# A change to a kernel

A Trainium2 kernel in raw Bass. Each change is traced through the code before it is run; then its result is given, and at the end why.

## The inputs

From the reference program:

~~~python
kernel_name = 'mk_prb_d2_jaxref_r8_b79b87'
~~~

The reference program's inputs, by name, type and shape:

~~~text
L0_attn_x: float32 [2, 2048, 256]
L0_attn_norm1_w: float32 [256]
L0_attn_wq: float32 [256, 128]
L0_attn_wk: float32 [256, 128]
L0_attn_wv: float32 [256, 256]
L0_attn_gk_w1: float32 [256, 16]
L0_attn_gk_w2: float32 [16, 128]
L0_attn_gk_b: float32 [128]
L0_attn_wg: float32 [256, 256]
L0_attn_gnorm_w: float32 [32]
L0_attn_wo: float32 [256, 256]
L0_attn_ffn_norm_w: float32 [256]
L0_attn_w_gate: float32 [256, 704]
L0_attn_w_up: float32 [256, 704]
L0_attn_w_down: float32 [704, 256]
L0_ffn_gate_w: float32 [14, 256]
L0_ffn_cls_w: float32 [14, 256]
L0_ffn_extra_scale: float32 [14]
L0_ffn_extra_bias: float32 [14]
L0_ffn_wg: float32 [14, 176, 256]
L0_ffn_wu: float32 [14, 176, 256]
L0_ffn_wd: float32 [14, 256, 176]
L0_ffn_sg: float32 [352, 256]
L0_ffn_su: float32 [352, 256]
L0_ffn_sd: float32 [256, 352]
L1_attn_norm_w: float32 [256]
L1_attn_in_proj_w: float32 [6448, 256]
L1_attn_conv_w: float32 [3072, 4]
L1_attn_conv_b: float32 [3072]
L1_attn_dt_bias: float32 [48]
L1_attn_A_log: float32 [48]
L1_attn_D_param: float32 [48]
L1_attn_inner_norm_w: float32 [3072]
L1_attn_out_proj_w: float32 [256, 3072]
L1_attn_conv_state: float32 [1, 3072, 3]
L1_attn_ssm_state: float32 [1, 48, 128, 64]
L1_ffn_router_w: float32 [256, 16]
L1_ffn_gate_w: float32 [16, 256, 96]
L1_ffn_up_w: float32 [16, 256, 96]
L1_ffn_down_w: float32 [16, 96, 256]
~~~

## The kernel

This version passes the check below. Parts that the changes do not touch are left out, as marked.

~~~python
from contextlib import ExitStack
import concourse.bass as bass
from concourse import mybir
F32 = mybir.dt.float32
F32R = mybir.dt.float32r
U32 = mybir.dt.uint32
I32 = mybir.dt.int32
ACT = mybir.ActivationFunctionType
ALU = mybir.AluOpType
AX = mybir.AxisListType
P = 128
B, T, D = 2, 2048, 256
KD = D // P
TS = 512
NS = T // TS
NJ = TS // P
# ... lines 17 to 20 left out
E0, NE = 14, 16
IN0, SH0, IN1 = 176, 352, 96
NB, NB1 = 80, 48
HM, PH, NST = 48, 64, 128
# ... lines 25 to 63 left out
    act.activation(out, x, ACT.Ln, bias=eps).then_inc(ph[name + "_ln"], 1)
    need(act, ph, **{name + "_ln": 1})
    act.activation(out, out, ACT.Exp, scale=-0.5).then_inc(ph[name], 1)
def program(nc, xT, table, gla_w, gla_wo, wbc, moe0, ffn0, moe1, mamba, a_dram, outT):
    ctx = ExitStack()
    with ctx:
# ... lines 70 to 73 left out
        bank = ctx.enter_context(nc.psum_tensor("bank", [P, 8, TS], F32))
        tab = sb("tab", [P, TABLE_W])
        def col(name):
            a, b = _cols[name]
            return tab[:, a:b]
# ... lines 79 to 84 left out
        down_drams = (nc.dram_tensor("down0_scratch", (2, IN0 // 2, E0, D), F32, kind="Internal").ap(),
                      nc.dram_tensor("down1_scratch", (IN1, NE, D), F32, kind="Internal").ap())
# ... lines 87 to 98 left out
        ea_drams = tuple(nc.dram_tensor(f"ea_scratch{b}", (HM, T), F32, kind="Internal").ap() for b in range(B))
        dec_dram = nc.dram_tensor("dec_scratch", (B * NS * HM * NJ,), F32, kind="Internal").ap()
        f_dram = nc.dram_tensor("f_scratch", (B * NS, 2, P, KD, TS), F32, kind="Internal").ap()
        ffn_dram = nc.dram_tensor("ffn_split", (ffn0.shape[0] + -(-SH0 // P), P, 2 * MLP_W), F32, kind="Internal").ap()
        acc_dram = nc.dram_tensor("acc_scratch", (B, P, KD, T), F32, kind="Internal").ap()
# ... lines 104 to 113 left out
        st = {n: sb(n, shape) for n, shape in (
            ("b_tok", [P, B * T // P, NST]),
            ("c_feat", [P, B * T]),
            ("cb", [P, B * T // P, P]),
            ("a_tok", [P, B * T // P, HM]),
            ("w_tok", [P, B * T // P, HM]))}
# ... lines 120 to 167 left out
    dve.tensor_scalar(out["expert"], numbers[:, 0], float(E - 1), 0.0, ALU.min, ALU.add).then_inc(p, 1)
# ... lines 169 to 180 left out
    dve.tensor_copy(out["place"], found[:]).then_inc(p, 1)
PLACE_OPS = 30
def layer0(nc, pool, bank, xT, gla_w, gla_wo, ffn0, m_dram, ffn_dram, wi_dram, wo_dram, acc_dram, moe0, moe1, down_drams, rows_dram,
           sorted_dram, disp, swdge, col, colk):
    G = B * NS
# ... lines 186 to 188 left out
    NG = G * NJ
    MLP, RF = MLP_W, 3
    with ExitStack() as own:
        def sb(name, shape, dt=F32):
            return own.enter_context(nc.sbuf_tensor("l0_" + name, shape, dt))
# ... lines 194 to 196 left out
        small = sb("small", [P, 2])
        x = sb("x", [P, KD, TS])
        zeros = sb("zeros", [P, D])
        ph = Phase(nc, pool)
# ... lines 201 to 222 left out
        xc, sq = sb("xc", [P, KD, TS]), sb("sq", [P, KD, TS])
        ln = sb("ln", [P, 2, TS])
        r2 = sb("r2", [P, TS])
        xn = sb("xn", [P, 3, KD, TS])
        base = sb("base", [P, 3, KD, TS])
        h = sb("h", [P, KD, TS])
        h_hi, h_lo = sb("h_hi", [P, KD, TS], F32R), sb("h_lo", [P, KD, TS], F32R)
        rt = router_tiles(sb, "rt0_")
        v = sb("v", [P, 2, NJ, D])
        sgate = sb("sgate", [P, 2, KD, TS])
        g_l, g_m, cum, rest, eb, enb = (sb(n, [P, TS]) for n in ("g_l", "g_m", "cum", "rest", "eb", "enb"))
# ... lines 234 to 239 left out
        one_all, pick_all, comb_all = (sb(n, [P, NG, E0]) for n in ("one_all", "pick_all", "comb_all"))
# ... lines 241 to 245 left out
        x_tok = xo[:].rearrange("p k t -> p (k t)").rearrange("p (j d) -> p j d", d=D)
        og_hi, og_lo = sb("og_hi", [P, KD, TS], F32R), sb("og_lo", [P, KD, TS], F32R)
        y = sb("y", [P, KD, TS])
        f_hi, f_lo = sb("f_hi0", [P, KD, TS], F32R), sb("f_lo0", [P, KD, TS], F32R)
# ... lines 250 to 253 left out
        ph = Phase(nc, pool)
# ... lines 255 to 257 left out
        def done(eng, name, g, per=1):
            if g >= 0:
                eng.wait_ge(ph[name], (g + 1) * per)
        def has(g):
            return 0 <= g < G
        def both(a):
            return a.unsqueeze(1).broadcast_to([P, KD, TS])
# ... lines 265 to 268 left out
        def at(g):
            return g // NS, slice(g % NS * TS, (g % NS + 1) * TS)
# ... lines 271 to 282 left out
        BEATS = range(-1, G + 2)
# ... lines 284 to 526 left out
                def variance(a):
                    done(pe, "sq", a)
                    for k in range(KD):
                        i = pe.matmul(bank[:, 2, :], col("mean"), sq[:, k, :], start=k == 0, stop=k == KD - 1)
                    i.then_inc(ph["var"], 1)
# ... lines 532 to 777 left out
                        pl.tensor_tensor(base[:, a % 3], x[:], xn[:, a % 3], ALU.add).then_inc(ph["base"], 1)
# ... lines 779 to 840 left out
                    dve.tensor_tensor(xn[:, a % 3], xc[:], both(ln[:, 1, :]), ALU.mult).then_inc(ph["xn"], 1)
# ... lines 842 to 854 left out
                    dve.tensor_tensor(f_lo[:], y[:], f_hi[:].bitcast(F32), ALU.subtract).then_inc(ph["f_lo"], 1)
                def wide(t):
                    return t.broadcast_to([P, NJ, E0])
# ... lines 858 to 860 left out
                    dve.scalar_tensor_tensor(rt["one"][:, :, 0:E0], rt["gate"][:], 1.0, lg[:, :, E0:2 * E0],
                                             ALU.add, ALU.mult).then_inc(ph["gated"], 1)
                    done(dve, "gated", a)
                    dve.scalar_tensor_tensor(rt["lg"][:, :, 0:E0], rt["one"][:, :, 0:E0], 0.5, lg[:, :, 0:E0],
                                             ALU.mult, ALU.mult).then_inc(ph["lg"], 1)
# ... lines 866 to 871 left out
                    dve.tensor_tensor(rt["sh"][:, :, 0:E0], rt["bi"][:, :, 0:E0], wide(rt["m"][:, :, 0:1]), ALU.subtract)\
# ... lines 873 to 879 left out
                    dve.tensor_tensor(rt["pr"][:, :, 0:E0], rt["ex"][:, :, 0:E0], wide(rt["m"][:, :, 2:3]), ALU.mult)\
# ... lines 881 to 884 left out
                    dve.tensor_tensor(rt["sh"][:, :, 0:E0], rt["pr"][:, :, 0:E0],
                                      col("scale0").unsqueeze(1).broadcast_to([P, NJ, E0]), ALU.mult).then_inc(ph["scaled"], 1)
# ... lines 887 to 901 left out
                    dve.tensor_tensor(pick, pick, one, ALU.add).then_inc(ph["pick"], 1)
                    done(dve, "pick", a)
                    done(dve, "scaled", a)
                    dve.scalar_tensor_tensor(comb, rt["sh"][:, :, 0:E0], 1.0, pick, ALU.add, ALU.mult).then_inc(ph["comb"], 1)
# ... lines 906 to 982 left out
                    dve.tensor_tensor(base[:, c % 3], bank[:, 0:2, :], base[:, c % 3], ALU.add).then_inc(ph["acc"], 1)
                def centre(a):
                    done(dve, "mean", a)
                    dve.tensor_tensor(xc[:], x[:], both(bank[:, 2, :]), ALU.subtract).then_inc(ph["xc"], 1)
# ... lines 987 to 1061 left out
def experts(nc, pool, bank, moe0, down_dram, sorted_dram, out_dram, disp, swdge, col):
# ... lines 1063 to 1065 left out
    with ExitStack() as own:
# ... lines 1067 to 1114 left out
        with ExitStack() as blocks:
# ... lines 1116 to 1121 left out
            XT, UG, HT, OUT = 0, 2, 4, 6
            ph = Phase(nc, pool)
            def done(eng, name, n):
                if n >= 0:
                    eng.wait_ge(ph[name], n + 1)
            def has(n):
                return 0 <= n < NB
# ... lines 1129 to 1131 left out
            with nc.Block(no_gpsimd_drain=True) as block:
# ... lines 1133 to 1150 left out
                def _(pe):
# ... lines 1152 to 1188 left out
                    for k in BEATS:
# ... lines 1190 to 1193 left out
                        if has(k + 1):
                            _, v = nc.values_load_multi_w_load_instructions(disp["expert"][0:1, k + 1:k + 2],
# ... lines 1196 to 1202 left out
                def _(act):
# ... lines 1204 to 1232 left out
                def _(dve):
# ... lines 1234 to 1257 left out
def front(nc, pool, bank, wbc, acc_dram, rows_out, sorted_dram, f_dram, a_drams, ea_drams, dec_dram, disp, disp1, swdge,
          st, x_all, col, colk):
    G = B * NS
    NG = NS * NJ
    with ExitStack() as own:
        def sb(name, shape, dt=F32):
            return own.enter_context(nc.sbuf_tensor("fr_" + name, shape, dt))
        w_hi, w_lo = sb("bc_hi", [P, KD, D], F32R), sb("bc_lo", [P, KD, D], F32R)
        neg_a, small = sb("neg_a", [HM, 2]), sb("small", [P, 1])
        zeros = sb("zeros", [P, D])
        ph = Phase(nc, pool)
        with nc.sbuf_tensor("fr_bc_raw", [P, KD, D], F32) as w_raw, nc.Block(no_gpsimd_drain=True) as block:
            @block.sync
            def _(sp):
# ... lines 1272 to 1274 left out
            def _(act):
                act.activation(neg_a[:, 0:1], col("A_log")[0:HM], ACT.Exp).then_inc(ph["exp"], 1)
            @block.vector
            def _(dve):
# ... lines 1279 to 1287 left out
        RA = 3
        acc = sb("acc", [P, RA, KD, TS])
        ring = sb("ring", [P, 2, NJ, 2, D])
        z = sb("z", [P, NJ, D])
        xc, sq = sb("xc", [P, KD, TS]), sb("sq", [P, KD, TS])
        ln = sb("ln", [P, 2, TS])
        xn = sb("xn", [P, 2, KD, TS])
        hm = sb("hm", [P, KD, TS])
        f_hi, f_lo = sb("f_hi", [P, KD, TS], F32R), sb("f_lo", [P, KD, TS], F32R)
        b_feat = sb("b_feat", [P, TS])
        q = sb("dt_q", [HM, 12, TS])
        absz, ez, u, lnu, d, corr, ru, mx, dt, adt, a_log, rest = (q[:, i, :] for i in range(12))
        ends = sb("dt_ends", [HM, NJ])
        rt = router_tiles(sb, "rt_")
        one_all, pick_all, comb_all = (sb(n, [P, G * NJ, NE]) for n in ("one_all", "pick_all", "comb_all"))
        count, numbers, found = sb("count", [P, 5, NE]), sb("numbers", [P, 2, NB1]), sb("found", [P, 2, NG])
        ph = Phase(nc, pool)
        def done(eng, name, g, per=1):
            if g >= 0:
                eng.wait_ge(ph[name], (g + 1) * per)
        def has(g):
            return 0 <= g < G
        def at(g):
            return g // NS, slice(g % NS * TS, (g % NS + 1) * TS)
        def both(t):
            return t.unsqueeze(1).broadcast_to([P, KD, TS])
        def groups(g):
            return slice(g * NJ, (g + 1) * NJ)
# ... lines 1316 to 1324 stand in the diff
                def fetch(g):
                    bb, ts = at(g)
                    if g >= RA:
                        sp.wait_ge(ph[f"kept{g % RA}"], g // RA * 16)
                    sp.dma_start(acc[:, g % RA], acc_dram[bb, :, :, ts]).then_inc(ph[f"acc{g % RA}"], 16)
                fetch(0)
                n = sorted_dram.shape[0] // 4
                for i in range(4):
# ... lines 1333 to 1351 stand in the diff
                done(sp, "a_out", G - 1, 48)
                for r in range(RA):
                    sp.wait_ge(ph[f"kept{r}"], ((G - 1 - r) // RA + 1) * 16)
# ... lines 1355 to 1361 stand in the diff
                            i = pe.transpose(bank[:, k, j * P:(j + 1) * P], z[:, j, k * P:(k + 1) * P], col("ident"))
                    i.then_inc(ph["turned"], 1)
                def steps(c):
                    done(pe, "hm", c, KD)
                    done(pe, "mx", c - 1)
                    done(pe, "absz", c - 1)
                    for k in range(KD):
                        i = pe.matmul(bank[0:HM, 6, :], colk("wdt")[:, k, :], hm[:, k, :], start=k == 0, stop=k == KD - 1)
                    i.then_inc(ph["dt_ps"], 1)
                def logits(c):
# ... lines 1372 to 1377 left out
                    i.then_inc(ph["logits"], 1)
                def mean(a):
# ... lines 1380 to 1383 left out
                    i.then_inc(ph["mean"], 1)
                def variance(a):
                    done(pe, "sq", a)
                    for k in range(KD):
                        i = pe.matmul(bank[:, 2, :], col("mean"), sq[:, k, :], start=k == 0, stop=k == KD - 1)
                    i.then_inc(ph["var"], 1)
                def project(c):
                    done(pe, "f_lo", c)
                    done(pe, "cb", c - 1)
                    done(pe, "c_feat", c - 1)
                    for m in range(2):
                        for k in range(KD):
                            cs = slice(m * P, m * P + P)
                            i = mm3(pe, bank[:, 4 + m, :], (w_hi[:, k, cs], w_lo[:, k, cs]),
# ... lines 1398 to 1404 stand in the diff
                            i = pe.transpose(bank[:, j // 2, o:o + P], xn[:, c % 2, k, j * P:(j + 1) * P], col("ident"))
                    i.then_inc(ph["xt"], 1)
# ... lines 1407 to 1414 stand in the diff
                def scores(c):
                    done(pe, "c_feat", c)
                    for j in range(NJ):
                        o = c * TS + j * P
                        i = pe.matmul(bank[:, 4, j * P:(j + 1) * P], b_feat[:, j * P:(j + 1) * P],
                                      st["c_feat"][:, o:o + P], start=True, stop=True)
                    i.then_inc(ph["cb_ps"], 1)
                def tokens(c):
                    done(pe, "wend", c)
                    done(pe, "lg", min(c + 1, G - 1))
                    for m, src in ((0, a_log), (1, rest)):
                        for j in range(NJ):
                            o = 64 + (m * NJ + j) * HM
                            i = pe.transpose(bank[:, 3, o:o + HM], src[:, j * P:(j + 1) * P], col("ident")[0:HM, 0:HM])
                    i.then_inc(ph["at_ps"], 1)
                def ranks(bb):
                    done(pe, "comb", (bb + 1) * NS - 1)
                    done(pe, "b_tok", (bb + 1) * NS - 1)
                    n = NG * NE
                    pick = pick_all[:, bb * NG:(bb + 1) * NG, :].rearrange("p g e -> p (g e)")
# ... lines 1435 to 1441 stand in the diff
                        steps(c)
# ... lines 1443 to 1470 stand in the diff
                            n = a * NJ + j
                            act.wait_ge(swdge[f"in{a % 2}{j}"], (a // 2 + 1) * 32)
                            act.activation(z[:, j], ring[:, a % 2, j, 0, :], ACT.Copy, scale=disp["weight"][:, 0, n:n + 1])\
# ... lines 1474 to 1483 stand in the diff
                        done(act, "at_ps", c - 1)
                        for m, n in ((0, "a_tok"), (1, "w_tok")):
# ... lines 1486 to 1513 stand in the diff
                        done(act, "bt_ps", c)
                        act.activation(st["b_tok"][:, groups(c), :].rearrange("p j n -> p (j n)"), bank[:, 7, :], ACT.Copy)\
                            .then_inc(ph["b_tok"], 1)
# ... lines 1517 to 1523 stand in the diff
            def _(pl):
                def gather(g):
                    done(pl, "z", g - 2, NJ)
                    for j in range(NJ):
                        n = g * NJ + j
                        if j >= 2:
                            pl.wait_ge(swdge[f"in{g % 2}{j - 2}"], (g // 2 + 1) * 32)
                        for c in range(2):
                            pl.indirect_dma_start(ring[:, g % 2, j, c, :], None, rows_out[:],
                                                  bass.IndirectOffsetOnAxis(ap=disp["place"][:, c, n:n + 1], axis=0))\
# ... lines 1534 to 1546 stand in the diff
                        done(pl, "x_tok", NS - 1)
                        for n in range(*SCATTER[k]):
                            for i in range(2):
                                m = 2 * n + i
                                if m >= 4:
                                    pl.wait_ge(swdge[f"sent0{m % 4}"], m // 4 * 16)
                                pl.indirect_dma_start(sorted_dram[:], bass.IndirectOffsetOnAxis(ap=disp1["place"][:, i, n:n + 1], axis=0),
                                                      x_all[:, n, :], None).then_inc(swdge[f"sent0{m % 4}"], 16)
# ... lines 1555 to 1561 stand in the diff
                            done(dve, "first", n)
# ... lines 1563 to 1656 stand in the diff
                    bb = routed(k + 1)
                    if bb is not None:
                        done(dve, "ranks", bb)
                        js = slice(bb * NG, (bb + 1) * NG)
                        spare = ring[:].rearrange("p a j c d -> p (a j c d)") if bb else \
# ... lines 1662 to 1669 left out
def experts1(nc, pool, bank, moe1, down_dram, sorted_dram, rows_out, acc_dram, disp1, swdge, x_all, col):
    G = B * NS
    NI = moe1.shape[0]
    GU, HH, Q = 2 * IN1, IN1, 8
    N = B * NB1
    NG = NS * NJ
    with ExitStack() as own:
# ... lines 1677 to 1681 left out
        with ExitStack() as setup:
# ... lines 1683 to 1691 left out
            def place(i):
# ... lines 1693 to 1695 left out
            with nc.Block(no_gpsimd_drain=True) as block:
                @block.sync
                def _(sp):
                    sp.wait_ge(swdge["ordered1"], NI * 16)
                    for h in range(2):
                        sp.dma_start(wd_raw[:, half(h)], down_dram[:, half(h)]).then_inc(ph[f"down{h}"], 16)
                        for i in range(h * RG // 2, (h + 1) * RG // 2):
                            sp.dma_start(place(i), moe1[i, :, 0:2 * KD * P]).then_inc(ph[f"raw{i}"], 16)
                    for i in range(RG, NI):
                        if (i - RG) % 4 == 0:
                            sp.wait_ge(ph["down_low"], (i - RG) // 4 + 1)
                        sp.dma_start(place(i), moe1[i, :, 0:2 * KD * P]).then_inc(ph[f"raw{i}"], 16)
                @block.scalar
                def _(act):
                    for i in range(NI):
                        if i in (0, RG // 2):
                            h = i // (RG // 2)
                            act.wait_ge(ph[f"down{h}"], 16)
                            act.activation(wd_hi[:, half(h)], wd_raw[:, half(h)], ACT.Copy).then_inc(ph["down_high"], 1)
                        act.wait_ge(ph[f"raw{i}"], 16)
                        for k in range(KD):
                            act.activation(columns(gu_hi, i, k), tile_of(i, k), ACT.Copy).then_inc(ph["high"], 1)
                @block.vector
                def _(dve):
# ... lines 1720 to 1735 left out
        acc = sb("acc", [P, 2, KD, TS])
        ring = x_all[:, 0:4 * NJ, :].rearrange("p (a j c) d -> p a j c d", a=2, c=2)
        z = x_all[:, 4 * NJ:5 * NJ, :]
        IN, UG, HT, OUT, SUM = 0, 2, 4, 5, 6
        ph = Phase(nc, pool)
        def done(eng, name, n, per=1):
            if n >= 0:
                eng.wait_ge(ph[name], (n + 1) * per)
        def has(n):
            return 0 <= n < N
        def rows(n):
            return slice(n * P, (n + 1) * P)
        def at(g):
            return g // NS, slice(g % NS * TS, (g % NS + 1) * TS)
        FIRST, EVERY = NB1 + 12, 8
        BEATS = range(-2, N + 3)
        def sent(eng, b):
            for r in range(4):
                eng.wait_ge(swdge[f"sent{b}{r}"], NG // 2 * 16)
# ... lines 1755 to 1757 left out
        with nc.Block(no_gpsimd_drain=True) as block:
            @block.sync
            def _(sp):
                def fetch(g):
                    bb, ts = at(g)
                    if g >= 2:
                        sp.wait_ge(ph[f"kept{g % 2}"], g // 2 * 16)
                    sp.dma_start(acc[:, g % 2], acc_dram[bb, :, :, ts]).then_inc(ph[f"acc{g % 2}"], 16)
                def keep(g):
                    bb, ts = at(g)
                    done(sp, "sum", g)
                    sp.dma_start(acc_dram[bb, :, :, ts], acc[:, g % 2]).then_inc(ph[f"kept{g % 2}"], 16)
# ... lines 1770 to 1789 left out
                    if g + 2 < G:
                        fetch(g + 2)
                for r in range(2):
# ... lines 1793 to 1799 stand in the diff
                    for k in range(KD):
                        i = pe.transpose(bank[:, IN + n % 2, k * P:(k + 1) * P], x[:, n % RX, k * P:(k + 1) * P], col("ident"))
                    i.then_inc(ph["xt"], 1)
# ... lines 1803 to 1828 left out
                def rows_turned(g):
# ... lines 1830 to 1834 left out
                    i.then_inc(ph["turned"], 1)
                for k in BEATS:
                    if has(k + 2):
# ... lines 1838 to 1847 stand in the diff
                        down(k - 2)
                    if slice_of(k - 1) is not None:
                        rows_turned(slice_of(k - 1))
# ... lines 1851 to 1853 left out
            def _(act):
# ... lines 1855 to 1859 left out
                def tanh(n):
                    done(act, "gu", n)
                    done(act, "gated", n - 2)
                    act.activation(th[:, n % 2], bank[:, UG + n % 2, 0:HH], ACT.Tanh, scale=0.5).then_inc(ph["th"], 1)
                def hidden_high(n):
                    done(act, "ht", n)
                    done(act, "out", n - 2)
                    act.activation(h_hi[:, n % 2], bank[0:HH, HT, 0:P], ACT.Copy, scale=0.5).then_inc(ph["h_hi"], 1)
                def out(n):
# ... lines 1869 to 1871 left out
                    act.activation(y[:, n % RO], bank[:, OUT, 0:D], ACT.Copy).then_inc(ph["y"], 1)
# ... lines 1873 to 1893 left out
            def _(pl):
# ... lines 1895 to 1918 left out
            def _(dve):
                def low(n):
                    done(dve, "x_hi", n)
                    dve.tensor_tensor(x_lo[:, n % 2].rearrange("p k t -> p (k t)"), bank[:, IN + n % 2, 0:D],
                                      x_hi[:, n % 2].rearrange("p k t -> p (k t)").bitcast(F32), ALU.subtract).then_inc(ph["x_lo"], 1)
# ... lines 1924 to 1960 left out
    t = {n: sb(tag + n, [P, NJ, NE]) for n in ("lg", "sh", "ex", "pr", "bi", "pick", "one")}
# ... lines 1962 to 1967 left out
def ssm(nc, pool, bank, m_dram, wi_dram, wo_dram, a_drams, ea_drams, dec_dram, acc_dram, f_dram, outT, st, vec_dram, swdge, col):
    with ExitStack() as own:
        def sb(name, shape, dt=F32):
            return own.enter_context(nc.sbuf_tensor(name, shape, dt))
        b_tok, c_feat, cb, a_tok, w_tok = (st[n] for n in ("b_tok", "c_feat", "cb", "a_tok", "w_tok"))
        G = B * NS
        N, R, HALF = G * NCT, 3, NCT // 2
# ... lines 1975 to 1977 left out
        ea = sb("ea", [P, R, TS])
# ... lines 1979 to 1988 left out
        x_tok, xd = sb("x_tok", [P, NJ, P]), sb("xd", [P, NJ, P])
# ... lines 1990 to 1995 left out
        acc = sb("acc", [P, KD, TS])
        X, Z, XT, INTRA, INTER, UPD, OUT = 1, 0, 2, 3, 4, 5, 6
        ph = Phase(nc, pool)
        def done(eng, name, g, per=1):
            if g >= 0:
                eng.wait_ge(ph[name], (g + 1) * per)
        def landed(eng, name, g, per=16):
            eng.wait_ge(ph[f"{name}{g % R}"], (g // R + 1) * per)
        def has(g):
            return 0 <= g < N
# ... lines 2006 to 2011 left out
        BEATS = range(N + 6)
# ... lines 2013 to 2082 left out
                def project(g, dst, m, name):
                    s = g // NCT
                    if g % NCT == 0:
                        pe.wait_ge(ph[f"f{s % 2}"], (s // 2 + 1) * 32)
                    for k in range(KD):
                        a = (2 * k + m) * P
                        i = mm3(pe, bank[:, dst, :], (wi[:, g % R, a:a + P], wi[:, g % R, MP_IN + a:MP_IN + a + P]),
                                (f[:, s % 2, 0, k, :], f[:, s % 2, 1, k, :]), k == 0, k == KD - 1)
                    i.then_inc(ph[name], 1)
# ... lines 2092 to 2100 left out
                def update(g):
                    done(pe, "xd", g)
                    done(pe, "state", g - 1, NJ)
                    for j in range(NJ):
                        i = pe.matmul(bank[:, UPD, chunk(j)], b_tok[:, g // NCT * NJ + j, :], xd[:, j, :],
                                      start=True, stop=True)
                    i.then_inc(ph["u"], 1)
# ... lines 2108 to 2355 left out
                    dve.tensor_tensor(o, o, yr[:].unsqueeze(1).broadcast_to([P, KD, TS]), ALU.mult).then_inc(ph["scaled"], 1)
# ... lines 2357 to 2386 left out
        a0, _ = _cols[name]
# ... lines 2388 to 2433 left out
    for routed, shared, down in (("wg", "sg", False), ("wu", "su", False), ("wd", "sd", True)):
# ... lines 2435 to 2460 left out
~~~

## The check

Each version is built for the chip and then run in the instruction-level simulator with its race detector on. The run must end, and the outputs must be finite and agree with the reference within bounds. A version can fail by a data race, a semaphore race, a deadlock, NaN or inf, wrong values, a read of memory that it has not written, or a refusal by the build. The simulator fills memory that was never written with NaN and refuses most reads of bytes that still belong to an earlier tile. The race detector takes semaphore waits and drains, with what follows from them, as order. Queue order serves between TensorE's matmuls and transposes, except in the row-tile case below; on another engine it does not order a compute instruction's write after an earlier compute instruction's read, whatever the distance. It also counts as data races, when nothing orders them, two engines on one PSUM bank and 32-partition quadrant, reads included; two matmuls from different row tiles of one tiling mode into one bank and quadrant; and two Pool instructions in which different Q7 cores both read or both write the same 16 partitions, the cores being counted from each operand's start partition. A wait on an engine's compute instruction covers its earlier compute instructions. Most reads of SBUF or PSUM bytes last written under another tensor's name are refused, padding included.

## Change 1, to the kernel above

~~~diff
--- before.py
+++ after.py
@@ -1316,9 +1316,9 @@
         def wide(t):
             return t.broadcast_to([P, NJ, NE])
         def routed(k):
-            return (k - 1) // NS - 1 if k > 1 and (k - 1) % NS == 0 else None
-        BEATS = range(G + 2)
-        SCATTER = {NS + 2: (0, 5), NS + 3: (5, 10), NS + 4: (10, NG)}
+            return (k - 2) // NS - 1 if k > 2 and (k - 2) % NS == 0 else None
+        BEATS = range(G + 3)
+        SCATTER = {NS + 3: (0, 5), NS + 4: (5, 10), NS + 5: (10, NG)}
         with nc.Block(no_gpsimd_drain=True) as block:
             @block.sync
             def _(sp):
@@ -1333,19 +1333,21 @@
                     sp.dma_start(sorted_dram[i * n:(i + 1) * n].rearrange("(p r) d -> p r d", p=P),
                                  zeros[:].unsqueeze(1).broadcast_to([P, n // P, D])).then_inc(ph["cleared"], 16)
                 for k in BEATS:
-                    a, c = k, k - 1
+                    a, b, c = k, k - 1, k - 2
                     if has(a + 1):
                         fetch(a + 1)
+                    if has(b):
+                        bb, ts = at(b)
+                        done(sp, "base", b)
+                        sp.dma_start(acc_dram[bb, :, :, ts], acc[:, b % RA]).then_inc(ph[f"kept{b % RA}"], 16)
+                        done(sp, "f_lo", b)
+                        sp.dma_start(f_dram[b, 0], f_hi[:].bitcast(F32)).then_inc(ph["f_kept"], 16)
+                        sp.dma_start(f_dram[b, 1], f_lo[:].bitcast(F32)).then_inc(ph["f_kept"], 16)
                     if has(c):
                         bb, ts = at(c)
-                        done(sp, "base", c)
-                        sp.dma_start(acc_dram[bb, :, :, ts], acc[:, c % RA]).then_inc(ph[f"kept{c % RA}"], 16)
-                        done(sp, "f_lo", c)
-                        sp.dma_start(f_dram[c, 0], f_hi[:].bitcast(F32)).then_inc(ph["f_kept"], 16)
-                        sp.dma_start(f_dram[c, 1], f_lo[:].bitcast(F32)).then_inc(ph["f_kept"], 16)
                         done(sp, "ea", c)
                         sp.dma_start(a_drams[bb][:, ts], a_log).then_inc(ph["a_out"], 16)
-                        sp.dma_start(ea_drams[bb][:, ts], absz).then_inc(ph["a_out"], 16)
+                        sp.dma_start(ea_drams[bb][:, ts], ru).then_inc(ph["a_out"], 16)
                         sp.dma_start(dec_dram[c * (HM * NJ):(c + 1) * (HM * NJ)].rearrange("(h j) -> h j", h=HM),
                                      ends[:]).then_inc(ph["a_out"], 16)
                 done(sp, "f_kept", G - 1, 32)
@@ -1355,7 +1357,7 @@
             @block.tensor
             def _(pe):
                 def rows_turned(a):
-                    done(pe, "x_tok", a - 2)
+                    done(pe, "x_tok", a - 3)
                     for j in range(NJ):
                         done(pe, "z", a * NJ + j)
                         for k in range(KD):
@@ -1398,7 +1400,7 @@
                                     (f_hi[:, k, :], f_lo[:, k, :]), k == 0, k == KD - 1)
                     i.then_inc(ph["bc_ps"], 1)
                 def token_rows(c):
-                    done(pe, "acc_sum", min(c + 1, G - 1))
+                    done(pe, "acc_sum", min(c + 2, G - 1))
                     for j in range(NJ):
                         for k in range(KD):
                             o = (j % 2) * D + k * P
@@ -1407,8 +1409,8 @@
                 def turn(c):
                     done(pe, "b_feat", c)
                     done(pe, "b_tok", c - 1)
-                    if routed(c + 1) is not None:
-                        done(pe, "place", routed(c + 1), PLACE_OPS)
+                    if routed(c + 2) is not None:
+                        done(pe, "place", routed(c + 2), PLACE_OPS)
                     for j in range(NJ):
                         i = pe.transpose(bank[:, 7, j * P:(j + 1) * P], b_feat[:, j * P:(j + 1) * P], col("ident"))
                     i.then_inc(ph["bt_ps"], 1)
@@ -1435,7 +1437,7 @@
                     pe.matmul(bank[:, 7, 0:n], col("causal128"), pick, start=True, stop=True)
                     pe.matmul(bank[:, 7, n:2 * n], col("mean"), pick, start=True, stop=True).then_inc(ph["ranks"], 1)
                 for k in BEATS:
-                    a, c = k, k - 1
+                    a, c = k, k - 2
                     if routed(k) is not None:
                         ranks(routed(k))
                     if has(c):
@@ -1443,28 +1445,22 @@
                         logits(c)
                     if has(a):
                         rows_turned(a)
+                    if has(c):
+                        project(c)
                     if has(c - 1):
                         tokens(c - 1)
-                    if has(c):
-                        project(c)
                     if has(a):
                         mean(a)
                     if has(c):
                         token_rows(c)
-                    if has(a):
-                        variance(a)
-                    if has(c):
                         turn(c)
                         scores(c)
+                    if has(a):
+                        variance(a)
             @block.scalar
             def _(act):
                 for k in BEATS:
-                    a, c = k, k - 1
-                    if has(c):
-                        done(act, "hm", c, KD)
-                        done(act, "bc_ps", c - 1)
-                        done(act, "f_kept", c - 1, 32)
-                        act.activation(f_hi[:], hm[:], ACT.Copy).then_inc(ph["f_hi"], 1)
+                    a, b, c = k, k - 1, k - 2
                     if has(a):
                         done(act, "turned", a - 1)
                         for j in range(NJ):
@@ -1474,10 +1470,27 @@
                                 .then_inc(ph["first"], 1)
                     if has(c):
                         done(act, "dt_ps", c)
-                        done(act, "a_out", c - 1, 48)
                         act.activation(absz, bank[0:HM, 6, :], ACT.Abs, bias=col("dt_bias")[0:HM]).then_inc(ph["absz"], 1)
                         done(act, "absz", c)
                         act.activation(ez, absz, ACT.Exp, scale=-1.0).then_inc(ph["ez"], 1)
+                    if has(b):
+                        done(act, "var", b)
+                        done(act, "hm", b - 1, KD)
+                        done(act, "xn", b - 1)
+                        act.activation(ln[:, 0, :], bank[:, 2, :], ACT.Ln, bias=small[:], scale=1.0 + 1e-5).then_inc(ph["rr_ln"], 1)
+                        act.activation(ln[:, 1, :], bank[:, 2, :], ACT.Ln, bias=col("eps5")).then_inc(ph["ln_out"], 1)
+                    if has(c):
+                        done(act, "u", c)
+                        act.activation(lnu, u, ACT.Ln).then_inc(ph["lnu"], 1)
+                    if has(b):
+                        done(act, "ln_out", b)
+                        act.activation(ln[:, 1, :], ln[:, 1, :], ACT.Exp, scale=-0.5).then_inc(ph["rstd"], 1)
+                        done(act, "rr_ln", b)
+                        act.activation(ln[:, 0, :], ln[:, 0, :], ACT.Exp, scale=-0.5).then_inc(ph["rr"], 1)
+                    if has(c):
+                        done(act, "lnu", c)
+                        done(act, "a_out", c - 1, 48)
+                        act.activation(ru, lnu, ACT.Exp, scale=-1.0).then_inc(ph["ru"], 1)
                         done(act, "shifted", c)
                         act.activation(rt["ex"][:], rt["sh"][:], ACT.Exp).then_inc(ph["rexp"], 1)
                     if has(c - 1):
@@ -1486,28 +1499,20 @@
                             i = act.activation(st[n][:, groups(c - 1), :].rearrange("p j h -> p (j h)"),
                                                bank[:, 3, 64 + m * NJ * HM:64 + (m + 1) * NJ * HM], ACT.Copy)
                         i.then_inc(ph["tok"], 1)
+                    if has(c):
+                        done(act, "bc_ps", c)
+                        act.activation(b_feat[:], bank[:, 4, :], ACT.Copy).then_inc(ph["b_feat"], 1)
+                        act.activation(st["c_feat"][:, c * TS:(c + 1) * TS], bank[:, 5, :], ACT.Copy).then_inc(ph["c_feat"], 1)
+                    if has(b):
+                        done(act, "hm", b, KD)
+                        done(act, "bc_ps", b - 1)
+                        done(act, "f_kept", b - 1, 32)
+                        act.activation(f_hi[:], hm[:], ACT.Copy).then_inc(ph["f_hi"], 1)
                     if has(a):
                         done(act, "xc", a)
                         done(act, "var", a - 1)
                         act.activation(sq[:], xc[:], ACT.Square).then_inc(ph["sq"], 1)
                     if has(c):
-                        done(act, "bc_ps", c)
-                        act.activation(b_feat[:], bank[:, 4, :], ACT.Copy).then_inc(ph["b_feat"], 1)
-                        act.activation(st["c_feat"][:, c * TS:(c + 1) * TS], bank[:, 5, :], ACT.Copy).then_inc(ph["c_feat"], 1)
-                        done(act, "u", c)
-                        act.activation(lnu, u, ACT.Ln).then_inc(ph["lnu"], 1)
-                    if has(a):
-                        done(act, "var", a)
-                        done(act, "hm", a - 1, KD)
-                        act.activation(ln[:, 0, :], bank[:, 2, :], ACT.Ln, bias=small[:], scale=1.0 + 1e-5).then_inc(ph["rr_ln"], 1)
-                        act.activation(ln[:, 1, :], bank[:, 2, :], ACT.Ln, bias=col("eps5")).then_inc(ph["ln_out"], 1)
-                        done(act, "ln_out", a)
-                        act.activation(ln[:, 1, :], ln[:, 1, :], ACT.Exp, scale=-0.5).then_inc(ph["rstd"], 1)
-                        done(act, "rr_ln", a)
-                        act.activation(ln[:, 0, :], ln[:, 0, :], ACT.Exp, scale=-0.5).then_inc(ph["rr"], 1)
-                    if has(c):
-                        done(act, "lnu", c)
-                        act.activation(ru, lnu, ACT.Exp, scale=-1.0).then_inc(ph["ru"], 1)
                         done(act, "xt", c)
                         act.activation(x_all[:, groups(c), :].rearrange("p (q j) d -> p q (j d)", q=2), bank[:, 0:2, :], ACT.Copy)\
                             .then_inc(ph["x_tok"], 1)
@@ -1517,7 +1522,7 @@
                         done(act, "a", c)
                         act.activation(ends[:], a_log[:, P - 1::P], ACT.Exp).then_inc(ph["ends"], 1)
                         done(act, "ends", c)
-                        act.activation(absz, a_log, ACT.Exp).then_inc(ph["ea"], 1)
+                        act.activation(ru, a_log, ACT.Exp).then_inc(ph["ea"], 1)
                         done(act, "rest", c)
                         act.activation(rest, rest, ACT.Exp).then_inc(ph["wend"], 1)
             @block.gpsimd
@@ -1534,13 +1539,13 @@
                                 .then_inc(swdge[f"in{g % 2}{j}"], 16)
                 gather(0)
                 for k in BEATS:
-                    a, c = k, k - 1
-                    if has(c):
-                        done(pl, "xn", c)
-                        done(pl, "xc", c)
-                        pl.tensor_tensor(acc[:, c % RA], acc[:, c % RA], xn[:, c % 2], ALU.add).then_inc(ph["base"], 1)
+                    a, b = k, k - 1
                     if has(a + 1):
                         gather(a + 1)
+                    if has(b):
+                        done(pl, "xn", b)
+                        done(pl, "xc", b)
+                        pl.tensor_tensor(acc[:, b % RA], acc[:, b % RA], xn[:, b % 2], ALU.add).then_inc(ph["base"], 1)
                     if k in SCATTER:
                         done(pl, "place", 0, PLACE_OPS)
                         done(pl, "cleared", 3, 16)
@@ -1555,7 +1560,7 @@
             @block.vector
             def _(dve):
                 for k in BEATS:
-                    a, c = k, k - 1
+                    a, b, c = k, k - 1, k - 2
                     if has(a):
                         for j in range(NJ):
                             n = a * NJ + j
@@ -1563,94 +1568,97 @@
                             dve.scalar_tensor_tensor(z[:, j], ring[:, a % 2, j, 1, :], disp["weight"][:, 1, n:n + 1], z[:, j],
                                                      ALU.mult, ALU.add).then_inc(ph["z"], 1)
                     if has(c):
-                        done(dve, "logits", c)
-                        dve.tensor_copy(rt["lg"][:], bank[:, 3, 0:NJ * NE].rearrange("p (j e) -> p j e", j=NJ)).then_inc(ph["lg"], 1)
-                        done(dve, "f_hi", c)
-                        dve.tensor_tensor(f_lo[:], hm[:], f_hi[:].bitcast(F32), ALU.subtract).then_inc(ph["f_lo"], 1)
-                        done(dve, "lg", c)
-                        dve.tensor_reduce(rt["m"][:, :, 0:1], rt["lg"][:], AX.X, ALU.max).then_inc(ph["rmax"], 1)
-                        done(dve, "rmax", c)
-                        dve.tensor_tensor(rt["sh"][:], rt["lg"][:], wide(rt["m"][:, :, 0:1]), ALU.subtract).then_inc(ph["shifted"], 1)
-                    if has(a):
-                        dve.wait_ge(ph[f"acc{a % RA}"], (a // RA + 1) * 16)
-                        done(dve, "turned", a)
-                        dve.tensor_tensor(acc[:, a % RA], bank[:, 0:KD, :], acc[:, a % RA], ALU.add).then_inc(ph["acc_sum"], 1)
-                    if has(c):
                         done(dve, "dt_ps", c)
                         done(dve, "absz", c)
                         dve.tensor_scalar(mx, bank[0:HM, 6, :], col("dt_bias")[0:HM], 0.0, ALU.add, ALU.max).then_inc(ph["mx"], 1)
                         done(dve, "ez", c)
                         dve.tensor_scalar_add(u, ez, 1.0).then_inc(ph["u"], 1)
-                    if has(a):
-                        done(dve, "mean", a)
-                        dve.tensor_tensor(xc[:], acc[:, a % RA], both(bank[:, 2, :]), ALU.subtract).then_inc(ph["xc"], 1)
-                    if has(c):
+                        done(dve, "logits", c)
+                        dve.tensor_copy(rt["lg"][:], bank[:, 3, 0:NJ * NE].rearrange("p (j e) -> p j e", j=NJ)).then_inc(ph["lg"], 1)
                         done(dve, "u", c)
                         dve.tensor_scalar_add(d, u, -1.0).then_inc(ph["d"], 1)
+                        done(dve, "lg", c)
+                        dve.tensor_reduce(rt["m"][:, :, 0:1], rt["lg"][:], AX.X, ALU.max).then_inc(ph["rmax"], 1)
+                        done(dve, "d", c)
+                        dve.tensor_tensor(corr, ez, d, ALU.subtract).then_inc(ph["c"], 1)
+                        done(dve, "rmax", c)
+                        dve.tensor_tensor(rt["sh"][:], rt["lg"][:], wide(rt["m"][:, :, 0:1]), ALU.subtract).then_inc(ph["shifted"], 1)
+                    if has(a):
+                        dve.wait_ge(ph[f"acc{a % RA}"], (a // RA + 1) * 16)
+                        done(dve, "turned", a)
+                        dve.tensor_tensor(acc[:, a % RA], bank[:, 0:KD, :], acc[:, a % RA], ALU.add).then_inc(ph["acc_sum"], 1)
+                    if has(b):
+                        done(dve, "rstd", b)
+                        done(dve, "base", b - 2)
+                        done(dve, "xt", b - 2)
+                        dve.tensor_tensor(xn[:, b % 2], xc[:], both(ln[:, 1, :]), ALU.mult).then_inc(ph["xn"], 1)
+                        done(dve, "rr", b)
+                        done(dve, "f_hi", b - 1)
+                        done(dve, "dt_ps", b - 1)
+                        for i in range(KD):
+                            dve.scalar_tensor_tensor(hm[:, i, :], xc[:, i, :], col("norm_m")[:, i:i + 1], ln[:, 0, :],
+                                                     ALU.mult, ALU.mult).then_inc(ph["hm"], 1)
+                    if has(a):
+                        done(dve, "mean", a)
+                        done(dve, "xn", a - 1)
+                        done(dve, "hm", a - 1, KD)
+                        dve.tensor_tensor(xc[:], acc[:, a % RA], both(bank[:, 2, :]), ALU.subtract).then_inc(ph["xc"], 1)
+                    if has(c):
+                        done(dve, "c", c)
+                        done(dve, "ru", c)
+                        dve.tensor_tensor(d, corr, ru, ALU.mult).then_inc(ph["cr"], 1)
                         done(dve, "rexp", c)
                         dve.tensor_reduce(rt["m"][:, :, 1:2], rt["ex"][:], AX.X, ALU.add).then_inc(ph["rsum"], 1)
-                        done(dve, "d", c)
-                        dve.tensor_tensor(corr, ez, d, ALU.subtract).then_inc(ph["c"], 1)
+                        done(dve, "cr", c)
+                        done(dve, "lnu", c)
+                        dve.tensor_tensor(dt, lnu, d, ALU.add).then_inc(ph["sp"], 1)
                         done(dve, "rsum", c)
                         dve.reciprocal(rt["m"][:, :, 2:3], rt["m"][:, :, 1:2]).then_inc(ph["rrec"], 1)
+                        done(dve, "sp", c)
+                        done(dve, "mx", c)
+                        dve.tensor_tensor(dt, dt, mx, ALU.add).then_inc(ph["dt"], 1)
                         done(dve, "rrec", c)
                         dve.tensor_tensor(rt["pr"][:], rt["ex"][:], wide(rt["m"][:, :, 2:3]), ALU.mult).then_inc(ph["prob"], 1)
+                        done(dve, "dt", c)
+                        dve.tensor_scalar_mul(adt, dt, neg_a[:, 1:2]).then_inc(ph["adt"], 1)
                         done(dve, "prob", c)
                         for j in range(NJ):
                             dve.max(rt["top"][:, j, :], rt["pr"][:, j, :]).then_inc(ph["top"], 1)
+                        done(dve, "adt", c)
+                        done(dve, "at_ps", c - 1)
+                        done(dve, "a_out", c - 1, 48)
+                        dve.tensor_tensor_scan(a_log, col("scan128")[0:HM], adt, 0.0, ALU.mult, ALU.add).then_inc(ph["a"], 1)
                         done(dve, "top", c, NJ)
                         for j in range(NJ):
                             dve.max_index(rt["idx"][:, j, :], rt["top"][:, j, :], rt["pr"][:, j, :]).then_inc(ph["idx"], 1)
+                        done(dve, "a", c)
+                        a3 = a_log.rearrange("p (j t) -> p j t", j=NJ)
+                        dve.tensor_tensor(rest.rearrange("p (j t) -> p j t", j=NJ),
+                                          a3[:, :, P - 1:P].broadcast_to([HM, NJ, P]), a3, ALU.subtract).then_inc(ph["rest"], 1)
+                    if has(b):
+                        done(dve, "f_hi", b)
+                        done(dve, "bc_ps", b - 1)
+                        dve.tensor_tensor(f_lo[:], hm[:], f_hi[:].bitcast(F32), ALU.subtract).then_inc(ph["f_lo"], 1)
+                    if has(c):
+                        js = groups(c)
+                        one, pick, comb = one_all[:, js, :], pick_all[:, js, :], comb_all[:, js, :]
                         dve.tensor_tensor(rt["m"][:, :, 3:4], rt["top"][:, :, 0:1], rt["top"][:, :, 1:2], ALU.add)\
                             .then_inc(ph["topsum"], 1)
                         done(dve, "idx", c, NJ)
                         dve.tensor_copy(rt["idf"][:], rt["idx"][:]).then_inc(ph["idf"], 1)
                         done(dve, "topsum", c)
                         dve.reciprocal(rt["m"][:, :, 0:1], rt["m"][:, :, 3:4]).then_inc(ph["toprec"], 1)
-                    if has(a):
-                        done(dve, "rstd", a)
-                        done(dve, "base", a - 2)
-                        done(dve, "xt", a - 2)
-                        dve.tensor_tensor(xn[:, a % 2], xc[:], both(ln[:, 1, :]), ALU.mult).then_inc(ph["xn"], 1)
-                        done(dve, "rr", a)
-                        done(dve, "f_hi", a - 1)
-                        done(dve, "dt_ps", a - 1)
-                        for i in range(KD):
-                            dve.scalar_tensor_tensor(hm[:, i, :], xc[:, i, :], col("norm_m")[:, i:i + 1], ln[:, 0, :],
-                                                     ALU.mult, ALU.mult).then_inc(ph["hm"], 1)
-                    if has(c):
-                        js = groups(c)
-                        one, pick, comb = one_all[:, js, :], pick_all[:, js, :], comb_all[:, js, :]
-                        done(dve, "c", c)
-                        done(dve, "ru", c)
-                        dve.tensor_tensor(d, corr, ru, ALU.mult).then_inc(ph["cr"], 1)
                         done(dve, "idf", c)
                         io = col("iota")[:, 0:NE].unsqueeze(1).broadcast_to([P, NJ, NE])
                         dve.tensor_tensor(one, io, wide(rt["idf"][:, :, 0:1]), ALU.is_equal).then_inc(ph["hot"], 1)
-                        done(dve, "cr", c)
-                        done(dve, "lnu", c)
-                        dve.tensor_tensor(dt, lnu, d, ALU.add).then_inc(ph["sp"], 1)
                         dve.tensor_tensor(pick, io, wide(rt["idf"][:, :, 1:2]), ALU.is_equal).then_inc(ph["hot"], 1)
-                        done(dve, "sp", c)
-                        done(dve, "mx", c)
-                        dve.tensor_tensor(dt, dt, mx, ALU.add).then_inc(ph["dt"], 1)
+                        done(dve, "toprec", c)
+                        dve.tensor_tensor(rt["sh"][:], rt["pr"][:], wide(rt["m"][:, :, 0:1]), ALU.mult).then_inc(ph["scaled"], 1)
                         done(dve, "hot", c, 2)
                         dve.tensor_tensor(pick, pick, one, ALU.add).then_inc(ph["pick"], 1)
-                        done(dve, "dt", c)
-                        dve.tensor_scalar_mul(adt, dt, neg_a[:, 1:2]).then_inc(ph["adt"], 1)
-                        done(dve, "toprec", c)
-                        dve.tensor_tensor(rt["sh"][:], rt["pr"][:], wide(rt["m"][:, :, 0:1]), ALU.mult).then_inc(ph["scaled"], 1)
-                        done(dve, "adt", c)
-                        done(dve, "at_ps", c - 1)
-                        done(dve, "a_out", c - 1, 48)
-                        dve.tensor_tensor_scan(a_log, col("scan128")[0:HM], adt, 0.0, ALU.mult, ALU.add).then_inc(ph["a"], 1)
                         done(dve, "scaled", c)
                         done(dve, "pick", c)
                         dve.tensor_tensor(comb, rt["sh"][:], pick, ALU.mult).then_inc(ph["comb"], 1)
-                        done(dve, "a", c)
-                        a3 = a_log.rearrange("p (j t) -> p j t", j=NJ)
-                        dve.tensor_tensor(rest.rearrange("p (j t) -> p j t", j=NJ),
-                                          a3[:, :, P - 1:P].broadcast_to([HM, NJ, P]), a3, ALU.subtract).then_inc(ph["rest"], 1)
                         done(dve, "cb_ps", c)
                         dve.tensor_tensor(st["cb"][:, js, :], bank[:, 4, :].rearrange("p (j t) -> p j t", j=NJ),
                                           col("causal128").unsqueeze(1).broadcast_to([P, NJ, P]), ALU.mult).then_inc(ph["cb"], 1)
@@ -1793,7 +1801,7 @@
                     sp.wait_ge(ph[f"kept{r}"], G // 2 * 16)
             @block.tensor
             def _(pe):
-                expert = {}
+                expert, EL = {}, 4
                 def turn(n):
                     pe.wait_ge(ph[f"x{n % RX}"], (n // RX + 1) * 16)
                     done(pe, "x_lo", n - 2)
@@ -1838,10 +1846,11 @@
                         turn(k + 2)
                     if has(k):
                         gate_up(k)
-                    if has(k + 1):
-                        _, v = nc.values_load_multi_w_load_instructions(disp1["expert"][0:1, k + 1:k + 2],
+                    if has(k + 1) and (k + 1) % EL == 0:
+                        n = min(EL, N - k - 1)
+                        _, v = nc.values_load_multi_w_load_instructions(disp1["expert"][0:1, k + 1:k + 1 + n],
                                                                        engines=(mybir.EngineType.PE,), min_val=0, max_val=NE - 1)
-                        expert[k + 1] = v[0]
+                        expert.update({k + 1 + i: v[i] for i in range(n)})
                     if has(k - 1):
                         turn_hidden(k - 1)
                     if has(k - 2):
~~~

### Trace

1. Hunks in order.
   - `routed`, `BEATS`, `SCATTER` move one beat later (G = 8, NS = 4).
   - SP: `acc_dram`/`f_dram` stores go under b = k-1; `a_out` stores go under c = k-2, and `ea` is read from `ru` instead of `absz`.
   - PE: c = k-2; `x_tok` lag becomes 3, `acc_sum` lag 2, `place` uses `routed(c + 2)`; `project` goes ahead of `tokens`, `variance` goes last (banks 0-7).
   - ACT: the ln/rstd/rr group and `f_hi` move to b; `ru` takes the `a_out` wait and becomes the `ea` buffer.
   - Pool: gather comes before the base add, which is under b.
   - DVE: dt chain and router interleaved; xn/hm/f_lo under b; xc after xn/hm.
   - `experts1`: expert numbers loaded four at a time.

2. Trip ranges. `BEATS` is 0..10. SP's c reaches 7 at k=9; PE and ACT `tokens(c-1)` reach 7 at k=10. `routed(2)` is None, `routed(6)`=0, `routed(10)`=1. DVE calls `routed(k + 1)` at k=5 (c=3, `comb` 3 just issued) and at k=9 (c=7). PE issues `ranks` at k=6 and 10, after `comb` and `b_tok` of slices 3 and 7. `SCATTER` keys 7, 8, 9 lie in range. All work is covered.

3. Can the engines wait in a ring? Middle beat k=4: a=4, b=3, c=2.
   - PE `steps(2)` needs hm(2), issued in beat 3. `rows_turned(4)` needs z(4). `project(2)` needs f_lo(2) of beat 3. `tokens(1)` needs wend(1) of beat 3 and lg(2).
   - ACT does absz(2), ln(3) from var(3) of beat 3, lnu(2) after u(2), then ru(2).
   - DVE does u(2), shifted(2), acc_sum(4), xn(3)/hm(3) after rstd/rr(3), then xc(4) after mean(4), then cr(2) after ru(2).
   - ACT `f_hi(3)` needs hm(3) and bc_ps(2); sq(4) follows xc(4); PE's `variance(4)` stands last and needs sq(4).
   - DVE f_lo(3) needs f_hi(3) and bc_ps(2); neither depends on later DVE work. `turn(2)` needs b_feat(2), before sq in ACT order.
   No ring appears. At k=5, DVE's wait for `ranks` 0 is met by PE at the head of beat 6, needing only comb(3) and b_tok(3).

4. Three acc slots. Does a fetch overwrite a slot in use? At k=2, `fetch(3)` takes slot 0 and waits kept0 ≥ 16; the store of slice 0 was issued at k=1. That store waits base(0), which follows xc(0). The pool's `done(pl, "xc", b)` orders its write after the xc read. Closed.

5. Single-buffered xc, hm, ln.
   - xc(4) waits xn(3) and hm(3). ACT's sq(3) read is covered by xn(3) → rstd(3) → var(3) → sq(3).
   - ln(3) waits hm(2) and xn(2).
   - hm(3) waits f_hi(2) and dt_ps(2). Does the earlier DVE f_lo(2) read hm unordered? DVE waits on its own later increments, `topsum` of beat 3 and `lg` of beat 4, before hm(3); these cover f_lo(2). First trip: f_lo(0) at k=1, hm(1) at k=2, with `done(dve, "lg", 0)` between.
   - f_lo(3) is held by `bc_ps` 2, and by f_hi(3), itself behind `f_kept`. f_hi(3) cannot overtake f_lo(2), since bc_ps(2) waits f_lo(2).

6. xn has two slots. xn(3) overwrites slice 1: `base` 1 and `xt` 1 are waited. PE's logits(1) precedes xt(1), so either possible reader of that slot is covered.

7. `absz` loses its `a_out` wait. SP no longer reads it. ACT's ez(c-1) read is ordered before absz(c) by the intervening `done(act, "u", c-1)`, since u waits ez. `ru`: first write waits a_out(c-1) at 48 per slice; the second follows `done(act, "a", c)`, behind cr(c), its reader; SP waits `ea`. `ends` follows that same a_out wait. Closed.

8. Other scratch. lnu(c) waits u(c), after sp(c-1). `scan` waits at_ps(c-1) and a_out(c-1). Scaled `sh` follows rexp; sh(c) against comb(c-1)'s read is covered by the wait on rmax(c). The toprec write of m column 0 follows rexp, hence shifted. Each reordered read keeps its producer wait: `cr` has `c` and `ru`, `sp` has `cr` and `lnu`, `dt` has `sp` and `mx`, `comb` has `scaled` and `pick`.

9. Banks 0 and 1. rows_turned(a) waits x_tok(a-3), the last copy out; token_rows(c) waits acc_sum(a). At k=8 and 9 there is no rows_turned: may token_rows(6) write while ACT's x_tok(5) reads? The preceding `tokens(5)` waits wend(5), which ACT issues after x_tok(5). At k=9 tokens(6) does the same. The new order project, tokens, token_rows keeps this.

10. Bank 3. Could logits(c) write while ACT reads tok(c-2)? Lines 1372 to 1377 are left out, yet PE's previous `turn(c-1)` waits b_feat(c-1), which follows tok(c-2) on ACT. tokens waits lg(c) against the DVE read. Closed without the unseen lines.

11. Bank 2. mean(a) writes while ACT's two Ln reads of var(b) now fall in the same beat. The printed PE waits (hm c, f_lo c, lg c) do not imply `ln_out` b, and acc_sum(a) now precedes xn(b) on DVE. In the earlier order f_hi(c) ahead of acc_sum implied it. The body of `mean`, lines 1380 to 1383, is left out; with a loop and matmul like `variance`, it has room for two waits, but their names are not visible. The Trainium skill's PSUM page says two engines on one bank and quadrant collide, so this wait carries the change. No printed line shows it absent. variance(a) itself is safe: sq(a) waits xc(a), the reader of the mean.

12. Banks 4 to 7. project waits cb and c_feat of c-1; scores waits c_feat(c). The b_feat overwrite is behind bc_ps(c), hence cb(c-1), hence scores(c-1). Bank 6: steps waits mx and absz of c-1, and mx waits absz. Bank 7: turn waits b_tok(c-1), plus place at k=6.

13. Place's spare memory for bb=1 is `ring`, used at k=9; the last z was at k=7. The bb=0 alternative is on an unprinted line; relative to c it is used as before, and acc_sum(6) after it holds token_rows(4).

14. Pool: gather(a+1) waits z(a-1), so moving it earlier frees nothing unsafely; per-slot counts (g//2+1)*32 are unchanged.

15. `experts1`: k=-1 loads 0..3 and k=3 loads 4..7 after gate_up(3); the last, k=91, loads 92..95, as N=96. Every number is set before its gate_up, and `down(k-2)` still finds its own entry. Four values live on PE plus two older ones is modest; the Trainium skill does not say the register count.

16. Forecast: no printed line shows a ring, a lost wait or a wrong index. The riskiest access is mean(a) on bank 2 beside the Ln reads, resting on an unprinted wait; the riskiest visible one, token_rows at k=8, is closed by `done(pe, "wend", c)` in `tokens`. A pass is expected, with a data race as the alternative.

Verdict before the run: it passes the check (chance of passing: 80 in 100).

### Result

The version passed the check. It also gave the right result on a Trainium2 chip.

## Why change 1 passed

A near version failed with a data race:

~~~text
RaceCondition: Single-core race (core 0)
READ(fr_dt_q) without proper synchronization with prior op WRITE(fr_dt_q) which is Activation instruction #818, but this READ is only synchronized with Activation instructions through #812. The current op is SDMA packets on HWDGE queue of SP (qSPDynamicHW) engines 0,1,2,3,4,5,6,7,8,9,10,11,12,13,14,15 (#539 on engine 0).
Prior Instruction I-16295 : ACT Activation wait:S[sig20]>=2 out=[dt.float32@fr_dt_q_set:[[6144, 48], [1, 512]]] in=[dt.float32@bank_set+3072:[[4096, 48], [1, 512]], dt.float32@tab_set+2046:[[2392, 48], [1, 1]], 1, 0] func=ActivationFunctionType.Abs  update:S[sig30]++1
[cut]
~~~

From that version to this one:

~~~diff
--- before.py
+++ after.py
@@ -1348,5 +1348,5 @@
                         done(sp, "ea", c)
                         sp.dma_start(a_drams[bb][:, ts], a_log).then_inc(ph["a_out"], 16)
-                        sp.dma_start(ea_drams[bb][:, ts], absz).then_inc(ph["a_out"], 16)
+                        sp.dma_start(ea_drams[bb][:, ts], ru).then_inc(ph["a_out"], 16)
                         sp.dma_start(dec_dram[c * (HM * NJ):(c + 1) * (HM * NJ)].rearrange("(h j) -> h j", h=HM),
                                      ends[:]).then_inc(ph["a_out"], 16)
@@ -1446,8 +1446,8 @@
                     if has(a):
                         rows_turned(a)
+                    if has(c):
+                        project(c)
                     if has(c - 1):
                         tokens(c - 1)
-                    if has(c):
-                        project(c)
                     if has(a):
                         mean(a)
~~~

The riskiest place is the buffer that carries `ea` to DRAM. The change drops `done(act, "a_out", c - 1, 48)` ahead of the `Abs` write of `absz`, so that write no longer waits for SP's stores. This is safe because the result now lives in `ru`: ACT writes it with `act.activation(ru, a_log, ACT.Exp).then_inc(ph["ea"], 1)`, SP waits `ea` and stores `ru`, and the next write of `ru` stands behind that same `a_out` wait.

The near version's SP line still stored `absz`. The message names `ACT.Abs` with its output at offset 0 of `fr_dt_q`, which is `absz`, and a wait of at least 2, matching `dt_ps` for slice 1. The store is ordered only through #812. Counting ACT forward from `ea` of slice 0: one `wend` and four `z` activations lead to `Abs` of slice 1 as #818, so #812 is `ea` of slice 0. The store of slice 0 therefore races with that write. By the code it would also have stored something other than `Exp(a_log)` (values not run).

The deciding rule comes from the message and the check: a DMA read and an engine write of the same bytes need an order from semaphore waits or drains, with what follows from them.

The trace in hindsight. Step 7 decided it: `absz` may lose its wait because SP no longer reads it, which is what the near version lacked; `ru` carried the `a_out` wait in both.

Step 15's "two older ones" is false if `down` uses the loaded numbers: after the load at k=3, `down(1)`, `down(2)` and `down(3)` are still to come, so three. The body of `down` is left out.

Step 11 rests on the left-out body of `mean`; the pass settles, for the simulator, that its bank 2 write is ordered after the two Ln reads. Steps 6 and 10 avoid the left-out `logits` lines. Step 13 rests partly on the unprinted `spare` line for the first batch, and step 15 on an unstated register count; the build accepted it.

To carry over. When a result moves to another scratch buffer and a wait moves with it, check that the DMA reading the result names the new buffer, and that the next write of that buffer waits for the DMA's completion.
